# A change to a kernel

A Trainium2 kernel in Tile for eight cores. Each change is traced through the code before it is run; then its result is given, and at the end why.

## The inputs

From the reference program:

~~~python
kernel_name = 'mk_recurrent_d1_jaxref_r8_1856e0'
~~~

The reference program's inputs, by name, type and shape, before any split over the cores:

~~~text
L0_attn_x: bfloat16 [2, 1024, 512]
L0_attn_w_qkv: bfloat16 [1536, 512]
L0_attn_b_qkv: bfloat16 [1536]
L0_attn_w_out: bfloat16 [512, 512]
L0_attn_b_out: bfloat16 [512]
L0_ffn_w_gate: bfloat16 [8, 170, 64]
L0_ffn_w_up: bfloat16 [8, 170, 64]
L0_ffn_w_down: bfloat16 [8, 64, 170]
~~~

## The kernel

This version passes the check below.

~~~python
import numpy as np
import ml_dtypes
import concourse.bass as bass
import concourse.tile as tile
from concourse import mybir
from concourse.masks import make_identity
BF = mybir.dt.bfloat16
F32 = mybir.dt.float32
AF = mybir.ActivationFunctionType
ALU = mybir.AluOpType
AX = mybir.AxisListType
def input_shard_spec():
    return {"L0_attn_x": ("core_a", None, None)}
def _oct_struct():
    triples = [(1, 2, 3), (1, 4, 5), (1, 7, 6), (2, 4, 6), (2, 5, 7), (3, 4, 7), (3, 6, 5)]
    s = np.zeros((8, 8, 8), np.int64)
    s[0, 0, 0] = 1
    for i in range(1, 8):
        s[0, i, i] = 1
        s[i, 0, i] = 1
        s[i, i, 0] = -1
    for a, b, c in triples:
        for x, y, z in ((a, b, c), (b, c, a), (c, a, b)):
            s[x, y, z] = 1
            s[y, x, z] = -1
    return s
OCT = _oct_struct()
def _sign(i, k):
    return int(OCT[i ^ k, i, k])
def _tables():
    bf = ml_dtypes.bfloat16
    pos = np.arange(1024, dtype=np.float64)
    kal = np.zeros((4, 5, 4, 2, 1024), np.float32)
    qal = np.zeros((4, 5, 4, 2, 1024), np.float32)
    for r in range(4):
        for g in range(2):
            for j in range(4):
                v = (2.0 ** (-(8 * r + 2 * j + g + 1) / 4.0)) * pos
                a1 = v.astype(bf).astype(np.float64)
                a2 = (v - a1).astype(bf).astype(np.float64)
                a3 = (v - a1 - a2).astype(bf).astype(np.float64)
                kal[r, 0, j, g] = 1.0
                kal[r, 1, j, g] = a1
                kal[r, 2, j, g] = a2
                kal[r, 3, j, g] = a3
                kal[r, 4, j, g] = 1.0
                qal[r, 1:4, j, g] = 1.0
                qal[r, 4, j, g] = -v
    signs = np.zeros((128, 4), np.float32)
    for v, (s0, s1) in enumerate(((1, 1), (1, -1), (-1, 1), (-1, -1))):
        signs[:64, v] = s0
        signs[64:, v] = s1
    mk = np.zeros((128, 2, 128), np.float32)
    for p in range(128):
        mk[p, 0, p + 1 :] = -1e30
        mk[p, 1, :p] = -1e30
    return kal.astype(bf), qal.astype(bf), signs, mk.astype(bf)
VAR = {(1, 1): 0, (1, -1): 1, (-1, 1): 2, (-1, -1): 3}
def kernel(tc, ins, outs):
    nc = tc.nc
    x = ins["L0_attn_x"]
    wqkv = ins["L0_attn_w_qkv"]
    bqkv = ins["L0_attn_b_qkv"]
    wout = ins["L0_attn_w_out"]
    bout = ins["L0_attn_b_out"]
    wg, wu, wd = ins["L0_ffn_w_gate"], ins["L0_ffn_w_up"], ins["L0_ffn_w_down"]
    out = outs[0]
    kal_np, qal_np, signs_np, mk_np = _tables()
    t_kal = nc.inline_tensor(kal_np, name="t_kal")
    t_qal = nc.inline_tensor(qal_np, name="t_qal")
    t_signs = nc.inline_tensor(signs_np, name="t_signs")
    t_mk = nc.inline_tensor(mk_np, name="t_mk")
    groups = [list(range(8))]
    with (
        tc.sbuf_pool(name="const", bufs=1) as cp,
        tc.sbuf_pool(name="work", bufs=2) as wp,
        tc.sbuf_pool(name="pexp", bufs=6) as pp,
        tc.psum_pool(name="ps_s", bufs=3) as ps_s,
        tc.psum_pool(name="ps_st", bufs=2) as ps_st,
        tc.psum_pool(name="ps_o", bufs=1) as ps_o,
        tc.psum_pool(name="ps_m", bufs=2) as ps_m,
    ):
        pid = nc.sync.partition_id()
        r4 = pid % 4
        gpid = nc.gpsimd.partition_id()
        gr4 = gpid % 4
        tb4 = nc.tensor.partition_id() // 4 * 4
        xt = cp.tile([128, 8, 512], BF, name="xt")
        xv = x[0].rearrange("(t p) d -> p t d", p=128)
        nc.sync.dma_start(out=xt[:, 0:2], in_=xv[:, 0:2])
        nc.scalar.dma_start(out=xt[:, 2:4], in_=xv[:, 2:4])
        wq3 = cp.tile([128, 3, 512], BF, name="wq3")
        nc.sync.dma_start(
            out=wq3[:], in_=wqkv.rearrange("(k r) c -> r k c", k=3)[bass.ds(r4 * 128, 128)]
        )
        nc.scalar.dma_start(out=xt[:, 4:6], in_=xv[:, 4:6])
        nc.scalar.dma_start(out=xt[:, 6:8], in_=xv[:, 6:8])
        b3 = cp.tile([128, 3, 1], BF, name="b3")
        nc.sync.dma_start(
            out=b3[:], in_=bqkv.rearrange("(k r o) -> r k o", k=3, o=1)[bass.ds(r4 * 128, 128)]
        )
        mk = cp.tile([128, 2, 128], BF, name="mk")
        nc.sync.dma_start(out=mk[:], in_=t_mk[:])
        ident = cp.tile([128, 128], BF, name="ident")
        eps = cp.tile([128, 1], F32, name="eps")
        nc.gpsimd.memset(eps[:], 1e-5)
        warm = cp.tile([128, 1], F32, name="warm")
        nc.scalar.activation(warm[:], eps[:], AF.Sqrt)
        make_identity(nc, ident[:])
        kaug = cp.tile([128, 2, 1024], BF, name="kaug")
        nc.gpsimd.memset(kaug[:].rearrange("p g q -> p (g q)").bitcast(F32), 0.0)
        qp = cp.tile([128, 2, 4, 1024], BF, name="qp")
        nc.gpsimd.memset(qp[:].rearrange("p g j q -> p (g j q)").bitcast(F32), 0.0)
        nc.gpsimd.dma_start(
            out=kaug[0:20], in_=t_kal[bass.ds(gr4, 1)].rearrange("o r j g q -> (o r j) g q")
        )
        for j in range(4):
            nc.gpsimd.dma_start(
                out=qp[j : 17 + j : 4, :, j],
                in_=t_qal[bass.ds(gr4, 1)].rearrange("o r j g q -> (o r) j g q")[:, j],
            )
        wgu = cp.tile([85, 2, 2, 8, 64], BF, name="wgu")
        for m, w in enumerate((wg, wu)):
            for h in range(2):
                nc.scalar.dma_start(out=wgu[:, m, h], in_=w.rearrange("j (h p) d -> h p j d", h=2)[h])
        wdn = cp.tile([128, 4, 170], BF, name="wdn")
        nc.scalar.dma_start(out=wdn[:], in_=wd.rearrange("(t j) d o -> (j d) t o", j=2))
        signs = cp.tile([128, 4], F32, name="signs")
        nc.sync.dma_start(out=signs[:], in_=t_signs[:])
        wo = cp.tile([128, 4, 512], BF, name="wo")
        nc.sync.dma_start(out=wo[:], in_=wout.rearrange("(t p) c -> p t c", p=128))
        xo = cp.tile([128, 2, 512], BF, name="xo")
        for h in range(2):
            nc.sync.dma_start(out=xo[:, h], in_=x[0, bass.ds(512 * h + r4 * 128, 128), :])
        bo = cp.tile([128, 512], BF, name="bo")
        nc.gpsimd.memset(bo[:].bitcast(F32), 0.0)
        nc.sync.dma_start(out=bo[0:1, :], in_=bout.rearrange("(o c) -> o c", o=1))
        ones_f = cp.tile([128, 128], F32, name="ones_f")
        nc.gpsimd.memset(ones_f[:], 1.0)
        ones_r = cp.tile([128, 128], BF, name="ones_r")
        nc.gpsimd.memset(ones_r[:], 0.0)
        nc.gpsimd.memset(ones_r[0:1, :], 1.0)
        mt = cp.tile([128, 8, 2, 128], BF, name="mt")
        nc.gpsimd.memset(mt[:].rearrange("p t g c -> p (t g c)").bitcast(F32), 0.0)
        vv = cp.tile([128, 8, 8, 18], BF, name="vv")
        nc.gpsimd.memset(vv[:, :, :, 16:18], 1.0)
        zeros = cp.tile([128, 128], BF, name="zeros")
        nc.gpsimd.memset(zeros[:], 0.0)
        bias = cp.tile([128, 3], F32, name="bias")
        def st_tile(shape, dt):
            return ps_st.tile(shape, dt, name="st", tag="st")
        def s_tile(shape, dt):
            return ps_s.tile(shape, dt, name="s", tag="s")
        def m_tile(shape, dt):
            return ps_m.tile(shape, dt, name="m", tag="m")
        rr = [0]
        def h_tile(shape, dt):
            rr[0] ^= 1
            return (s_tile if rr[0] else st_tile)(shape, dt)
        mv = cp.tile([128, 8, 2], F32, name="mv")
        rstd = cp.tile([128, 8], F32, name="rstd")
        nmr = cp.tile([128, 8], F32, name="nmr")
        xn = cp.tile([128, 8, 512], BF, name="xn")
        xnT = cp.tile([128, 4, 1024], BF, name="xnT")
        xoT = cp.tile([128, 4, 4, 256], BF, name="xoT")
        def ln(ts, eng):
            for t in ts:
                st6 = wp.tile([128, 6], F32, name="st6", tag="st6", bufs=4)
                nc.vector.bn_stats(out=st6[:], in_=xt[:, t])
                nc.vector.bn_aggr(out=mv[:, t], in_=st6[:])
            a, b = ts[0], ts[-1] + 1
            sd = wp.tile([128, b - a], F32, name="sd", tag="sd")
            nc.scalar.activation(sd[:], mv[:, a:b, 1], AF.Sqrt, bias=eps[:])
            nc.vector.reciprocal(rstd[:, a:b], sd[:])
            nc.vector.scalar_tensor_tensor(
                out=nmr[:, a:b], in0=mv[:, a:b, 0], scalar=-1.0, in1=rstd[:, a:b], op0=ALU.mult, op1=ALU.mult
            )
            for t in ts:
                eng.tensor_scalar(
                    xn[:, t], xt[:, t], rstd[:, t : t + 1], nmr[:, t : t + 1], op0=ALU.mult, op1=ALU.add
                )
        def xT(t):
            ps = s_tile([128, 2, 4, 128], BF)
            for u in range(2):
                for c in range(4):
                    nc.tensor.transpose(ps[:, u, c], xn[:, t + u, 128 * c : 128 * c + 128], ident[:])
            return ps
        wqkT = cp.tile([128, 2, 4, 128], BF, name="wqkT")
        wvT = cp.tile([128, 4, 128], BF, name="wvT")
        perm = ident[:].rearrange("p (j g d) -> p g d j", j=4, g=2)
        for kind in (1, 0):
            ps = h_tile([128, 4, 128], F32)
            for c in range(4):
                nc.tensor.matmul(
                    ps[:, c].rearrange("p (g d j) -> p g d j", g=2, j=4), wq3[:, kind, 128 * c : 128 * c + 128], perm,
                    start=True, stop=True,
                )
            nc.scalar.copy(wqkT[:, kind], ps[:])
        permc = cp.tile([128, 128], BF, name="permc")
        nc.vector.tensor_copy(permc[:].rearrange("p (g d j) -> p g d j", g=2, j=4), perm)
        ps = h_tile([128, 2], F32)
        nc.tensor.matmul(ps[:], permc[:], b3[:, 0:2].rearrange("p k o -> p (k o)"), start=True, stop=True)
        nc.scalar.copy(bias[:, 0:2], ps[:])
        nc.gpsimd.tensor_copy(bias[:, 2:3], b3[:, 2])
        ps = h_tile([128, 4, 128], BF)
        for c in range(4):
            nc.tensor.transpose(ps[:, c], wq3[:, 2, 128 * c : 128 * c + 128], ident[:])
        nc.scalar.copy(wvT[:], ps[:])
        qd = cp.tile([128, 2, 1024], BF, name="qd")
        def proj(hf):
            cs = slice(512 * hf, 512 * hf + 512)
            for kind in (1, 0):
                ps = h_tile([128, 512], F32)
                for c in range(4):
                    nc.tensor.matmul(ps[:], wqkT[:, kind, c], xnT[:, c, cs], start=(c == 0), stop=(c == 3))
                for g in range(2):
                    gs = slice(64 * g, 64 * g + 64)
                    if kind == 1:
                        nc.scalar.activation(kaug[64:128, g, cs], ps[gs], AF.Identity, bias=bias[gs, 1:2])
                    else:
                        nc.vector.tensor_scalar(
                            qd[64:128, g, cs], ps[gs], bias[gs, 0:1], 0.25, op0=ALU.add, op1=ALU.mult
                        )
            for j in range(4):
                eng = (nc.sync, nc.gpsimd, nc.scalar, nc.sync)[j]
                eng.dma_start(out=qp[64 + j : 128 : 4, :, j, cs], in_=qd[64 + j : 128 : 4, :, cs])
            ps = h_tile([128, 4, 128], F32)
            for u in range(4):
                t = 4 * hf + u
                for c in range(4):
                    nc.tensor.matmul(
                        ps[:, u], xnT[:, c, 128 * t : 128 * t + 128], wvT[:, c], start=(c == 0), stop=(c == 3)
                    )
            nc.scalar.copy(
                vv[:, 4 * hf : 4 * hf + 4, :, 0:16], ps[:].rearrange("p u (h d) -> p u h d", h=8)
            )
        def turn(t, eng):
            ps = xT(t)
            eng(xnT[:, :, 128 * t : 128 * t + 256].rearrange("p c (u q) -> p u c q", u=2), ps[:])
        def own_dma(hf):
            nc.sync.dma_start(
                out=xoT[:, :, 0, 128 * hf : 128 * hf + 128], in_=xnT[:, :, bass.ds(512 * hf + r4 * 128, 128)]
            )
        sums = cp.tile([128, 3], F32, name="sums")
        nc.gpsimd.memset(sums[:], 0.0)
        junk = cp.tile([128, 1024], BF, name="junk")
        mean = cp.tile([128, 3], F32, name="mean")
        thr = cp.tile([128, 3], F32, name="thr")
        nthr = cp.tile([128, 3], F32, name="nthr")
        prod = cp.tile([128, 2], F32, name="prod")
        zhalf = prod[:, 1:2]
        tgu = cp.tile([85, 2, 2, 512], BF, name="tgu")
        wgu_f = wgu[:].rearrange("p m h j d -> p m h (j d)")
        tdn = cp.tile([128, 4, 170], BF, name="tdn")
        tT = cp.tile([128, 4, 2, 2, 170], BF, name="tT")
        aD = cp.tile([85, 2, 4, 512], BF, name="aD")
        woT = cp.tile([128, 4, 512], BF, name="woT")
        def ternary(dst, src, m, np_):
            tmp = wp.tile(list(src.shape), BF, name="tern", tag="tern")
            nc.vector.tensor_scalar(tmp[:], src, nthr[0:np_, m : m + 1], None, op0=ALU.is_lt)
            nc.vector.scalar_tensor_tensor(
                out=dst, in0=src, scalar=thr[0:np_, m : m + 1], in1=tmp[:], op0=ALU.is_gt, op1=ALU.subtract
            )
        def absums():
            for m in range(2):
                nc.scalar.activation(
                    junk[0:85], wgu[:, m].rearrange("p h j d -> p (h j d)"), AF.Abs, accum_out=sums[0:85, m : m + 1]
                )
            nc.scalar.activation(
                junk[:, 0:680], wdn[:].rearrange("p t o -> p (t o)"), AF.Abs, accum_out=sums[:, 2:3]
            )
        def scales():
            ps = m_tile([128, 3], F32)
            nc.tensor.matmul(ps[:], ones_f[:], sums[:], start=True, stop=True)
            nc.vector.tensor_scalar(mean[:], ps[:], 1.0 / 87040.0, None, op0=ALU.mult)
            nc.vector.tensor_scalar(thr[:], mean[:], 0.5, None, op0=ALU.mult)
            nc.vector.tensor_scalar(nthr[:], mean[:], -0.5, None, op0=ALU.mult)
            nc.vector.tensor_mul(prod[:, 0:1], mean[:, 0:1], mean[:, 1:2])
            nc.vector.scalar_tensor_tensor(
                out=prod[:, 1:2], in0=prod[:, 0:1], scalar=0.25, in1=mean[:, 2:3], op0=ALU.mult, op1=ALU.mult
            )
            for m in range(2):
                ternary(tgu[:, m], wgu_f[:, m], m, 85)
            ternary(tdn[:], wdn[:], 2, 128)
        def prep():
            for v in range(1, 4):
                nc.gpsimd.tensor_scalar(
                    xoT[:, :, v], xoT[:, :, 0], signs[:, v : v + 1], 1.0, op0=ALU.mult, op1=ALU.mult
                )
            for m in range(2):
                ps = m_tile([128, 4, 2, 86], BF)
                for jp in range(4):
                    for h in range(2):
                        nc.tensor.transpose(
                            ps[:, jp, h, 0:85], tgu[:, m, h, 128 * jp : 128 * jp + 128], ident[0:85, 0:85]
                        )
                nc.vector.tensor_copy(
                    tT[:, :, 0, m].rearrange("p j (h o) -> p j h o", h=2), ps[:, :, :, 0:85]
                )
                yield
            nc.sync.dma_start(out=tT[0:64, :, 1], in_=tT[64:128, :, 0])
            nc.sync.dma_start(out=tT[64:128, :, 1], in_=tT[0:64, :, 0])
            for c2 in range(2):
                ps = m_tile([128, 2, 4, 128], BF)
                for u in range(2):
                    c = 2 * c2 + u
                    for t in range(4):
                        nc.tensor.transpose(ps[:, u, t], wo[:, t, 128 * c : 128 * c + 128], ident[:])
                psf = ps[:].rearrange("p u t c -> p u (t c)")
                (nc.vector.tensor_copy if c2 == 0 else nc.scalar.copy)(woT[:, 2 * c2 : 2 * c2 + 2], psf)
                yield
            ps = m_tile([85, 2, 4, 128], BF)
            for h in range(2):
                for t in range(4):
                    nc.tensor.transpose(ps[:, h, t], tdn[:, t, 85 * h : 85 * h + 85], ident[:])
            psf = ps[:].rearrange("p h t c -> p h (t c)")
            nc.vector.tensor_copy(aD[:, :, 0], psf)
            nc.scalar.mul(aD[:, :, 1], psf, -1.0)
            nc.gpsimd.tensor_copy(aD[:, :, 2:4], aD[:, :, 0:2])
            yield
        ln([0, 1], nc.vector)
        turn(0, nc.vector.tensor_copy)
        ln([2, 3], nc.vector)
        turn(2, nc.scalar.copy)
        absums()
        proj(0)
        own_dma(0)
        ln([4, 5], nc.vector)
        ln([6, 7], nc.vector)
        nc.scalar.activation(warm[:], eps[:], AF.Exp)
        scales()
        turn(4, nc.vector.tensor_copy)
        turn(6, nc.scalar.copy)
        proj(1)
        own_dma(1)
        gout = cp.tile([128, 2, 512], F32, name="gout")
        hbs = [cp.tile([128, 8, 170], BF, name=f"hb{t}") for t in range(2)]
        hTs = [cp.tile([85, 16, 128], BF, name=f"hT{t}") for t in range(2)]
        def gate(tt, k):
            ps = m_tile([128, 2, 170], F32)
            for c in range(4):
                J = (2 * c) ^ k
                v = VAR[(_sign(2 * c, k), _sign(2 * c + 1, k))]
                nc.tensor.matmul(
                    ps[:], xoT[:, c, v, 128 * tt : 128 * tt + 128], tT[:, J // 2, J % 2],
                    start=(c == 0), stop=(c == 3),
                )
            th = wp.tile([128, 170], F32, name="th", tag="th")
            nc.scalar.activation(th[:], ps[:, 0], AF.Tanh, scale=thr[:, 0:1])
            gu = wp.tile([128, 2, 170], F32, name="gu", tag="gu")
            nc.scalar.copy(gu[:], ps[:])
            pr = wp.tile([128, 170], F32, name="pr", tag="pr")
            nc.gpsimd.tensor_mul(pr[:], gu[:, 0], gu[:, 1])
            pt_ = wp.tile([128, 170], F32, name="pt_", tag="pt_")
            nc.gpsimd.tensor_mul(pt_[:], pr[:], th[:])
            nc.gpsimd.tensor_add(hbs[tt][:, k], pt_[:], pr[:])
        def hturn(tt, q):
            ps = m_tile([85, 8, 128], BF)
            for u in range(8):
                nc.tensor.transpose(
                    ps[:, u], hbs[tt][:].rearrange("p k (h o) -> p (k h) o", h=2)[:, 8 * q + u], ident[:]
                )
            nc.vector.tensor_copy(hTs[tt][:, 8 * q : 8 * q + 8], ps[:])
        def down(tt, kk):
            ps = m_tile([128, 128], F32)
            n = 0
            for i in range(8):
                k0, k1 = 2 * kk, 2 * kk + 1
                j0, j1 = i ^ k0, i ^ k1
                b0 = j0 + (0 if _sign(i, k0) > 0 else 8)
                b1 = j1 + (0 if _sign(i, k1) > 0 else 8)
                while b1 < b0:
                    b1 += 16
                for h in range(2):
                    rhs = aD[:, h].rearrange("p s c -> p (s c)")
                    step = b1 - b0
                    rhs = rhs.rearrange("p (b d) -> p b d", d=64)[:, b0 : b1 + 1 : step]
                    nc.tensor.matmul(
                        ps[:].rearrange("p (a d) -> p a d", a=2), hTs[tt][:, 2 * i + h], rhs,
                        start=(n == 0), stop=(n == 15),
                    )
                    n += 1
            tz = wp.tile([128, 128], F32, name="tz", tag="tz")
            nc.scalar.activation(tz[:], ps[:], AF.Tanh, scale=zhalf)
            zc = wp.tile([128, 128], F32, name="zc", tag="zc")
            nc.scalar.mul(zc[:], ps[:], zhalf)
            nc.gpsimd.tensor_mul(tz[:], tz[:], zc[:])
            nc.gpsimd.tensor_add(gout[:, tt, 128 * kk : 128 * kk + 128], tz[:], zc[:])
        def ffn_pieces():
            A, B = 1, 0
            P = [(gate, A, k) for k in range(5)] + [(hturn, A, 0)] + [(gate, A, k) for k in range(5, 8)]
            P += [(gate, B, 0), (hturn, A, 1), (gate, B, 1)]
            P += [(down, A, 0), (gate, B, 2), (down, A, 1), (gate, B, 3), (down, A, 2), (gate, B, 4), (down, A, 3)]
            P += [(hturn, B, 0), (gate, B, 5), (gate, B, 6), (gate, B, 7)]
            P += [None, (hturn, B, 1), (down, B, 0), (down, B, 1), (down, B, 2), (down, B, 3)]
            return P
        osend = [cp.tile([128, 8, 128], BF, name=f"osend{h}") for h in range(2)]
        orecv = [cp.tile([128, 8, 128], BF, name=f"orecv{h}") for h in range(2)]
        def max_pieces(c):
            return [(u, ch, j) for u in range(2) for ch in range(1 if c < 2 else 2) for j in range(4)]
        def s_width(c, u, ch):
            return min(128 * (2 * c + u + 1) - 512 * ch, 512)
        def s_piece(c, g, u, ch, j):
            qt = 2 * c + u
            n = s_width(c, u, ch)
            ps = s_tile([128, 512], F32)
            nc.tensor.matmul(
                ps[:, 0:n], qp[:, g, j, 128 * qt : 128 * qt + 128], kaug[:, g, 512 * ch : 512 * ch + n],
                start=True, stop=128 * qt - 512 * ch >= n, skip_group_check=True,
            )
            return ps
        def s_mask(c, u, ch, ps):
            diag = 128 * (2 * c + u) - 512 * ch
            if diag < 512:
                nc.tensor.matmul(
                    ps[:, diag : diag + 128], ident[:], mk[:, 0], start=False, stop=True, skip_group_check=True
                )
        pms = {}
        def s_max(c, g, u, ch, j, ps):
            n = s_width(c, u, ch)
            qt = 2 * c + u
            if c < 2:
                nc.vector.tensor_reduce(
                    out=mt[:, qt, g, j : j + 1], in_=ps[:, 0:n], axis=AX.X, op=ALU.max, negate=True
                )
                return
            if (c, g) not in pms:
                pms[c, g] = wp.tile([128, 2, 4, 2], F32, name="pm", tag="pm")
            nc.vector.tensor_reduce(
                out=pms[c, g][:, u, j, ch : ch + 1], in_=ps[:, 0:n], axis=AX.X, op=ALU.max
            )
        def max_combine(c, g):
            if c >= 2:
                nc.vector.tensor_reduce(
                    out=mt[:, 2 * c : 2 * c + 2, g, 0:4],
                    in_=pms[c, g][:], axis=AX.X, op=ALU.max, negate=True,
                )
        def max_post(c, g):
            ps = m_tile([128, 2, 128], BF)
            for u in range(2):
                nc.tensor.transpose(ps[:, u], mt[:, 2 * c + u, g], ident[:])
            mr = wp.tile([4, 256], BF, name="mr", tag="mr")
            nc.vector.tensor_copy(mr[:], ps[0:4].rearrange("p u q -> p (u q)"))
            for j in range(4):
                eng = nc.sync if j % 2 == 0 else nc.gpsimd
                eng.dma_start(out=qp[j : j + 1, g, j, 256 * c : 256 * c + 256], in_=mr[j : j + 1])
        def st_unit(c, g, j, kp):
            ps = st_tile([128, 512], F32)
            for kk in range(2):
                kb = 2 * kp + kk
                q0 = 256 * c + (128 if (kp == c and kk == 1) else 0)
                n = 256 * (c + 1) - q0
                nc.tensor.matmul(
                    ps[:, 256 * kk : 256 * kk + n], kaug[:, g, 128 * kb : 128 * kb + 128],
                    qp[:, g, j, q0 : q0 + n], start=(kk == 0), stop=(kp < c), skip_group_check=True,
                )
            return ps
        def st_exp(c, g, j, kp, ps):
            w = 512 if kp < c else 384
            if kp == c:
                for kk in range(2):
                    nc.tensor.matmul(
                        ps[:, 256 * kk : 256 * kk + 128], ident[:], mk[:, 1], start=False, stop=True,
                        skip_group_check=True,
                    )
            pt = pp.tile([128, 512], BF, name="pt", tag="pt")
            nc.scalar.activation(pt[:, 0:w], ps[:, 0:w], AF.Exp)
            return pt
        def pv(c, g, j, kp, pt, ops):
            for kk in range(2):
                kb = 2 * kp + kk
                for u in range(1 if (kp == c and kk == 1) else 0, 2):
                    col = 256 * kk + (0 if (kp == c and kk == 1) else 128 * u)
                    nc.tensor.matmul(
                        ops[:, u, 2 * j + g, 0:17], pt[:, col : col + 128], vv[:, kb, 2 * j + g, 0:17],
                        start=False, stop=False, skip_group_check=True,
                    )
        def norm_chunk(c, ops):
            rc = wp.tile([128, 2, 8, 1], F32, name="rc", tag="rc")
            nc.vector.reciprocal(rc[:], ops[:, :, :, 16:17])
            on = wp.tile([128, 2, 8, 16], BF, name="on", tag="on")
            nc.vector.tensor_mul(on[:], ops[:, :, :, 0:16], rc[:].to_broadcast([128, 2, 8, 16]))
            return on
        def send_chunk(c, on):
            h, s = c // 2, 2 * (c % 2)
            ps = m_tile([128, 2, 128], BF)
            for u in range(2):
                nc.tensor.transpose(ps[:, u], on[:, u].rearrange("p h d -> p (h d)"), ident[:])
            nc.vector.tensor_scalar(osend[h][:, s : s + 2], ps[:], bias[:, 2:3], None, op0=ALU.add)
            nc.scalar.activation(osend[h][:, s + 4 : s + 6], ps[:], AF.Identity, bias=bias[:, 2:3])
        def exchange_half(h):
            with tc.collective(replica_groups=groups, shared_outs=[orecv[h][:]], sems=1) as cc:
                (recv,) = cc.sems
                inc = cc.remote_dma_broadcast_einops(
                    orecv[h][:], osend[h][:], remote_sem=recv, rearrange="R p S f -> S p R f"
                )
                cc.wait_inc(recv, inc, acquire=[orecv[h][:]])
        def finish_half(h, parts):
            n = 512 // parts
            for i in range(parts):
                cs = slice(n * i, n * i + n)
                ps = m_tile([128, n], F32)
                nc.tensor.matmul(ps[:], ones_r[:], bo[:, cs], start=True, stop=False)
                for R in range(4):
                    nc.tensor.matmul(
                        ps[:], orecv[h][:, bass.ds(tb4 + R, 1)].rearrange("p o f -> p (o f)"), woT[:, R, cs],
                        start=False, stop=(R == 3),
                    )
                sg = wp.tile([128, n], F32, name="sg", tag="sg")
                nc.vector.tensor_mul(sg[:], ps[:], gout[:, h, cs])
                yo = cp.tile([128, n], BF, name=f"yown{h}{i}")
                ya = cp.tile([128, 8, n], BF, name=f"yall{h}{i}")
                nc.vector.tensor_add(yo[:], sg[:], xo[:, h, cs])
                with tc.collective(replica_groups=groups, shared_outs=[ya[:]], sems=1) as cc:
                    (recv,) = cc.sems
                    inc = cc.remote_dma_broadcast_einops(ya[:], yo[:], remote_sem=recv, repeat="R p f -> S p R f")
                    cc.wait_inc(recv, inc, acquire=[ya[:]])
                for b in range(2):
                    eng = nc.sync if b == 0 else nc.scalar
                    eng.dma_start(
                        out=out[b, 512 * h : 512 * h + 512, cs].rearrange("(r p) d -> p r d", p=128),
                        in_=ya[:, 4 * b : 4 * b + 4],
                    )
        def fill_gen():
            yield from prep()
            for p in ffn_pieces():
                if p is not None:
                    p[0](*p[1:])
                yield
        order = (0, 2, 3, 1)
        steps = [(c, g) for c in order for g in range(2)]
        units = [(c, g, j, kp) for c, g in steps for kp in range(c + 1) for j in range(4)]
        pieces = [(c, g) + p for c, g in steps for p in max_pieces(c)]
        cum_u, cum_p = [0], [0]
        for c, g in steps:
            cum_u.append(cum_u[-1] + 4 * (c + 1))
            cum_p.append(cum_p[-1] + len(max_pieces(c)))
        LEAD = 3
        marks = [(max(cum_u[n] - LEAD, 0), cum_p[n + 1]) for n in range(len(steps))]
        n_piece = 0
        def piece_target(i):
            prev = (0, cum_p[1])
            for a, p in marks[1:]:
                if i < a:
                    return prev[1] + -(-(p - prev[1]) * (i - prev[0] + 1) // (a - prev[0]))
                prev = (a, p)
            return prev[1]
        def run_pieces(upto):
            nonlocal_piece = state["piece"]
            while nonlocal_piece < upto:
                c, g, u, ch, j = pieces[nonlocal_piece]
                ps = s_piece(c, g, u, ch, j)
                s_mask(c, u, ch, ps)
                s_max(c, g, u, ch, j, ps)
                if (u, ch, j) == max_pieces(c)[-1]:
                    max_combine(c, g)
                    max_post(c, g)
                nonlocal_piece += 1
            state["piece"] = nonlocal_piece
        state = {"piece": 0, "filled": 0}
        run_pieces(cum_p[1])
        fill = fill_gen()
        n_fill = 36
        opss = {}
        pend, sends = [], []
        def do_pv(c, g, j, kp, pt):
            if c not in opss:
                opss[c] = ps_o.tile([128, 2, 8, 17], F32, name="ops", tag="ops")
                nc.tensor.matmul(
                    opss[c][:].rearrange("p a b d -> p (a b d)"), zeros[:], bo[:, 0:272], start=True, stop=False,
                    skip_group_check=True,
                )
            pv(c, g, j, kp, pt, opss[c])
            if (g, j, kp) == (1, 3, c):
                sends.append((c, norm_chunk(c, opss[c])))
        def do_send():
            c, on = sends.pop(0)
            send_chunk(c, on)
            if c == 3:
                exchange_half(1)
            if c == 1:
                exchange_half(0)
        def unit_step(i, un):
            pt = st_exp(*un, st_unit(*un))
            run_pieces(piece_target(i))
            while sends:
                do_send()
            while pend:
                u, p = pend.pop(0)
                do_pv(*u, p)
            pend.append((un, pt))
            want = 2 * (i + 1) if i < 8 else 16 + (i - 7) * 20 // 50
            while state["filled"] < min(want, n_fill):
                next(fill, None)
                state["filled"] += 1
            if i == len(units) - 5:
                finish_half(1, 1)
        n_auto = len(units) - 14
        for i, un in enumerate(units[:n_auto]):
            unit_step(i, un)
        manual = tc.manual_schedule(engines={mybir.EngineType.PE})
        manual.__enter__()
        for i, un in enumerate(units[n_auto:]):
            unit_step(n_auto + i, un)
        for u, p in pend:
            do_pv(*u, p)
        while sends:
            do_send()
        finish_half(0, 2)
        manual.__exit__(None, None, None)
~~~

## The check

Each version is built for the chip and then run in the instruction-level simulator with its race detector on. The run must end, and the outputs must be finite and agree with the reference within bounds. A version can fail by a data race, a semaphore race, a deadlock, NaN or inf, wrong values, a read of memory that it has not written, or a refusal by the build. The simulator fills memory that was never written with NaN and refuses most reads of bytes that still belong to an earlier tile. Tile gives a tile its slot at its first write; tiles of one tag take their slots in the order in which the code first writes them, while other ready work may be reordered; a deadlock over slots is found when the kernel is built. The race detector takes semaphore waits and drains, with what follows from them, as order. Queue order serves between TensorE's matmuls and transposes, except in the row-tile case below; on another engine it does not order a compute instruction's write after an earlier compute instruction's read, whatever the distance. It also counts as data races, when nothing orders them, two engines on one PSUM bank and 32-partition quadrant, reads included; two matmuls from different row tiles of one tiling mode into one bank and quadrant; and two Pool instructions in which different Q7 cores both read or both write the same 16 partitions, the cores being counted from each operand's start partition. A wait on an engine's compute instruction covers its earlier compute instructions. Most reads of SBUF or PSUM bytes last written under another tensor's name are refused, padding included.

## Change 1, to the kernel above

~~~diff
--- before.py
+++ after.py
@@ -127,14 +127,6 @@
         nc.scalar.dma_start(out=wdn[:], in_=wd.rearrange("(t j) d o -> (j d) t o", j=2))
         signs = cp.tile([128, 4], F32, name="signs")
         nc.sync.dma_start(out=signs[:], in_=t_signs[:])
-        wo = cp.tile([128, 4, 512], BF, name="wo")
-        nc.sync.dma_start(out=wo[:], in_=wout.rearrange("(t p) c -> p t c", p=128))
-        xo = cp.tile([128, 2, 512], BF, name="xo")
-        for h in range(2):
-            nc.sync.dma_start(out=xo[:, h], in_=x[0, bass.ds(512 * h + r4 * 128, 128), :])
-        bo = cp.tile([128, 512], BF, name="bo")
-        nc.gpsimd.memset(bo[:].bitcast(F32), 0.0)
-        nc.sync.dma_start(out=bo[0:1, :], in_=bout.rearrange("(o c) -> o c", o=1))
         ones_f = cp.tile([128, 128], F32, name="ones_f")
         nc.gpsimd.memset(ones_f[:], 1.0)
         ones_r = cp.tile([128, 128], BF, name="ones_r")
@@ -325,9 +317,17 @@
         absums()
         proj(0)
         own_dma(0)
+        wo = cp.tile([128, 4, 512], BF, name="wo")
+        nc.sync.dma_start(out=wo[:], in_=wout.rearrange("(t p) c -> p t c", p=128))
+        xo = cp.tile([128, 2, 512], BF, name="xo")
+        for h in range(2):
+            nc.sync.dma_start(out=xo[:, h], in_=x[0, bass.ds(512 * h + r4 * 128, 128), :])
+        bo = cp.tile([128, 512], BF, name="bo")
+        nc.gpsimd.memset(bo[:].bitcast(F32), 0.0)
+        nc.sync.dma_start(out=bo[0:1, :], in_=bout.rearrange("(o c) -> o c", o=1))
         ln([4, 5], nc.vector)
         ln([6, 7], nc.vector)
-        nc.scalar.activation(warm[:], eps[:], AF.Exp)
+        nc.scalar.activation(warm[:], rstd[:, 7:8], AF.Exp)
         scales()
         turn(4, nc.vector.tensor_copy)
         turn(6, nc.scalar.copy)
@@ -435,15 +435,17 @@
                     out=mt[:, 2 * c : 2 * c + 2, g, 0:4],
                     in_=pms[c, g][:], axis=AX.X, op=ALU.max, negate=True,
                 )
+        def diag_rows(g, c):
+            ap = qp[0:4, g, 0, 256 * c : 256 * c + 256]
+            (step, n), cols = ap.ap
+            return bass.AP(ap.tensor, ap.offset, [(step + 1024, n), cols])
         def max_post(c, g):
             ps = m_tile([128, 2, 128], BF)
             for u in range(2):
                 nc.tensor.transpose(ps[:, u], mt[:, 2 * c + u, g], ident[:])
             mr = wp.tile([4, 256], BF, name="mr", tag="mr")
             nc.vector.tensor_copy(mr[:], ps[0:4].rearrange("p u q -> p (u q)"))
-            for j in range(4):
-                eng = nc.sync if j % 2 == 0 else nc.gpsimd
-                eng.dma_start(out=qp[j : j + 1, g, j, 256 * c : 256 * c + 256], in_=mr[j : j + 1])
+            nc.sync.dma_start(out=diag_rows(g, c), in_=mr[:])
         def st_unit(c, g, j, kp):
             ps = st_tile([128, 512], F32)
             for kk in range(2):
@@ -535,7 +537,7 @@
         for c, g in steps:
             cum_u.append(cum_u[-1] + 4 * (c + 1))
             cum_p.append(cum_p[-1] + len(max_pieces(c)))
-        LEAD = 3
+        LEAD = 6
         marks = [(max(cum_u[n] - LEAD, 0), cum_p[n + 1]) for n in range(len(steps))]
         n_piece = 0
         def piece_target(i):
@@ -593,7 +595,7 @@
             while state["filled"] < min(want, n_fill):
                 next(fill, None)
                 state["filled"] += 1
-            if i == len(units) - 5:
+            if i == len(units) - 8:
                 finish_half(1, 1)
         n_auto = len(units) - 14
         for i, un in enumerate(units[:n_auto]):
~~~

### Trace

1. The hunks, in order.
 - Removed near the top: tiles `wo`, `xo`, `bo` (bufs=1 pool `const`), their sync DMAs and the Pool memset of `bo`.
 - The same block is added after `own_dma(0)`. The warm activation's input changes from `eps[:]` to `rstd[:, 7:8]`.
 - `diag_rows` is added. The four row DMAs of `max_post` (sync and gpsimd, one per j) become one sync DMA into a hand-built pattern on `qp`, from `mr`.
 - `LEAD` goes from 3 to 6, which changes `marks` and the interleaving of pieces using tags `s`, `m`, `pm`, `mr`.
 - `finish_half(1, 1)` moves from `i == len(units) - 5` to `- 8`. It uses tag `m`, `yown10`, `yall10` and a collective.

2. The moved tiles: is any read before its new writer? `wo` is read only in `prep()`, a generator first advanced inside `unit_step`. `xo` is read only in `finish_half`. `bo` is read in `do_pv` (`bo[:, 0:272]`) and in `finish_half`. All three are called after `run_pieces(cum_p[1])`, far below the new place. No function called between the old and new places names them. The names are bound in `kernel` before the closures run. `bo` is zeroed over all 128 partitions, then row 0 is loaded over it. That is a write after a write on one tile, which Tile tracks. Shapes and pool are unchanged, so the space sum does not move.

3. The warm activation: are the bytes of `rstd[:, 7:8]` written? `ln([6, 7])` has a=6, b=8 and writes `rstd[:, 6:8]` by reciprocal, just above. The value is one over sqrt(var + 1e-5), so at most about 316. Exp of 316 would overflow fp32, but that needs variance near zero. A row of 512 drawn inputs has no such variance unless the inputs are tiny, and `warm` is never read. The ACT operand is a legal [128,1] fp32 SBUF read. The new read also ties the Exp behind the last Sqrt, so its purpose is clear. Closed, subject to ordinary input scale.

4. `diag_rows`: what does it address? `qp` is [128, 2, 4, 1024], so one row is 8192 elements. The slice `qp[0:4, g, 0, 256c:256c+256]` drops its two integer indices, as `ps[:, c].rearrange("p (g d j) -> ...")` in the kernel shows such indices do. This leaves [[8192, 4], [1, 256]], and the unpacking into two entries works. The new step is 9216. For g=1, c=2 the offset is 4096 + 512 = 4608. Row j then lies at 4608 + 9216·j:
 - j=0: partition 0, element 4608.
 - j=1: 13824 = 8192 + 5632, partition 1, element 5632 = 4096 + 1024 + 512.
 - j=3: 32256 = 3·8192 + 7680, partition 3, element 7680 = 4096 + 3072 + 512.
 These are exactly `qp[j, g, j, 512:768]`. The largest end, for g=1, c=3, j=3, is 4096 + 3072 + 768 + 256 = 8192, just the row's end, so no row runs over. Source `mr` is [4, 256] bf16, the same shape and dtype, so there is no cast and HWDGE is legal.

5. Is a diagonal dim 0 allowed? The SBUF page of the Trainium skill demands a step of exactly one row of a compute engine's operand, and this operand belongs to a DMA. The DMA page warns of two cases: later dims that step partitions, and runs past the row's end. Here the partition comes from dim 0 and the later dim is a unit run inside the row, so neither warned case applies. The DMA slices `qp[64 + j : 128 : 4, ...]` already show a DMA dim 0 of more than one row. A step with an intra-row remainder is a different thing, and the Trainium skill does not say how it is treated. As a byte address, partition stride plus 2048 bytes is a plain constant step. This remains the main uncertainty.

6. Are the neighbours of this write ordered? `st_unit` reads `qp[:, g, j, q0:...]` for each j. `s_piece` of the same (c, g) reads those columns before. Both are TensorE accesses to the same tile, and Tile derives RAW and WAR from access patterns. If the tracker took the pattern as the column range of j=0 only, reads for j=1..3 would be unordered. If it uses flat extents or a bounding box, they wait. The code does not show which. The data dependency from `s_max` through `mt`, the transpose and `mr` already puts the DMA after all of this step's s matmuls. The later `st_unit` needs the RAW edge. The removed DMAs carried waits on `mr` and `qp`, which the single DMA needs too. Tag `mr` has 2 buffers, each released by one DMA.

7. `LEAD = 6`: steps are (0,0),(0,1),(2,0),(2,1),(3,0),(3,1),(1,0),(1,1), with cum_u = 0,4,8,20,32,48,64,72,80 and cum_p = 0,8,16,32,48,64,80,88,96. The marks start at 0,0,2,14,26,42,58,66. Does `piece_target` divide by zero? At i=0 the first mark has a=0, `0 < 0` is false, and prev becomes (0,16). Then i < 2 gives 16 + ceil(16·1/2) = 24. At i=1 it gives 32. At i=13 it gives 32 + 16·12/12 = 48, and at i=25 it gives 64. The divisor a − prev[0] is reached only when prev[0] ≤ i < a, so it is positive. At i=57 the target is 88, at i=65 it is 96, and from i=66 it returns 96.

8. Do the pieces of each step precede its units? Step (0,1) begins at unit 4 and its pieces end at i=0. Step (2,0) begins at 8 and they end at i=1. Step (1,1) begins at 72 and they end at i=65. Always earlier. Do earlier pieces read anything not ready? They need `qp` and `kaug`, complete after `proj(1)`. `s_piece` must see row j still zero for its own columns. Only its own `max_post` writes them, after the last piece.

9. Slots: tag `pm` has 2 buffers and steps use it one at a time, in order. Each `m` tile in `max_post` is transposed, copied and released in one call. `s` tiles are masked and reduced before the next. No tile of these tags is held across a call that needs the same tag to advance. `ops` has one buffer and its order is unchanged. No slot cycle.

10. `finish_half(1, 1)` now runs at i = 72. The last c=3 unit is 63. Its `do_pv` runs at i=64, which appends to `sends`, and `do_send` at i=65 runs `send_chunk(3)` and `exchange_half(1)`. Chunk 2 was sent earlier, so `osend[1]` is full. So 72 is after 65, and `orecv[1]` has its producer.
 `gout[:, 1]` needs `down(1, 0..3)`. Fill items are 5 from `prep` plus 19 up to `down(A, 3)`, giving 24. `want` reaches 24 at i=27. Closed.

11. The manual PE section starts at unit 66, so the matmuls of `finish_half(1,1)` sit in code order at 72 and wait for every core's exchange. Those exchanges come from code at 65, needing no later PE work on any core, so the wait always ends. `exchange_half(0)` comes after the loop on all cores alike, so the collective order is the same everywhere. The `m` tile [128,512] fp32 fills one bank and is released by the multiply.

12. Everything but the diagonal DMA closes from the code. That access names the same bytes as the four DMAs it replaces, within the row and in DMA form. The risk left is how the builder, tracker or simulator takes a dim 0 step of 9216: a refusal, or a missed dependency on j=1..3. Nothing printed shows either, so a pass is the forecast. The line that closes it best is `[(step + 1024, n), cols]`, which lands exactly on `qp[j, g, j]`.

Verdict before the run: it passes the check (chance of passing: 69 in 100).

### Result

The version read memory that it had not written, or went out of bounds.

~~~text
concourse.bass_interp.WorkerFailure: Worker process crashed during simulation: 1 (exit code 1), 2 (exit code 1), 3 (exit code 1), 4 (exit code 1), 5 (exit code 1), 6 (exit code 1), 7 (exit code 1), 8 (exit code 1)
Worker 1 raised ValueError: qp_143: access pattern [[9216, 4], [1, 256]] at element offset 0, with 2-byte elements, spans bytes [0, 55808) of each partition, counted from the tensor's first byte there, but the tensor's bytes there are [0, 16384). On trn2 a run past the end does not wrap into the next partition: it lands on whatever is allocated after the tensor in the same one. Keep the access inside the tensor, or allocate one tensor that covers the whole range
(The other workers' errors are in this exception's `raised`, and on stderr.)
~~~

## Trying a fix

The message refuses the pattern `[[9216, 4], [1, 256]]` on `qp`: it counts dim 0 inside one partition. The arithmetic is (3·9216 + 256)·2 = 55808 bytes, against a row of 2·4·1024·2 = 16384. One row of `qp` is 8192 elements, and `(step + 1024, n)` in `diag_rows` makes 9216, which is no whole number of rows, so it cannot be a partition step. The first call, g=0 and c=0, gives the printed offset 0. No other printed pattern is hand-built. A repair can put row j of the maxima in block j with a dim 0 step of one row. A rectangular [4, 4, 256] write does this in one DMA if its off-diagonal blocks are zero. Those blocks of `qp` are zero already, so masking `mr` with `ident` keeps the single sync DMA the change wanted.

~~~diff
--- before.py
+++ after.py
@@ -436,15 +436,14 @@
                     in_=pms[c, g][:], axis=AX.X, op=ALU.max, negate=True,
                 )
-        def diag_rows(g, c):
-            ap = qp[0:4, g, 0, 256 * c : 256 * c + 256]
-            (step, n), cols = ap.ap
-            return bass.AP(ap.tensor, ap.offset, [(step + 1024, n), cols])
         def max_post(c, g):
             ps = m_tile([128, 2, 128], BF)
             for u in range(2):
                 nc.tensor.transpose(ps[:, u], mt[:, 2 * c + u, g], ident[:])
-            mr = wp.tile([4, 256], BF, name="mr", tag="mr")
-            nc.vector.tensor_copy(mr[:], ps[0:4].rearrange("p u q -> p (u q)"))
-            nc.sync.dma_start(out=diag_rows(g, c), in_=mr[:])
+            mr = wp.tile([4, 4, 256], BF, name="mr", tag="mr")
+            for j in range(4):
+                nc.vector.tensor_mul(
+                    mr[:, j], ps[0:4].rearrange("p u q -> p (u q)"), ident[0:4, j : j + 1].to_broadcast([4, 256])
+                )
+            nc.sync.dma_start(out=qp[0:4, g, :, 256 * c : 256 * c + 256], in_=mr[:])
         def st_unit(c, g, j, kp):
             ps = st_tile([128, 512], F32)
~~~

The destination now steps whole rows and stays within each one. Multiplying by 1 keeps the bf16 maxima exact, and the finite off-diagonal values become signed zeros, which add nothing to the scores. Both multiply inputs start at partition 0, and only one lies in PSUM. The two `mr` slots grow by 1536 bytes each, which should fit. The remaining risk is a fault hidden so far in `LEAD = 6` or in the earlier `finish_half(1, 1)`. Chance of passing: 85 in 100.

The patched version passed the check.

The run confirms that the rectangular write clears the refusal and gives right values, though the patched version was not run on a chip. It cures the fault: dim 0 of this DMA on `qp` now steps exactly one row. The single sync DMA stays. The price is four vector multiplies where one copy stood, larger `mr` slots, and zeros rewritten off the diagonal. `LEAD = 6` and the earlier `finish_half(1, 1)` passed only together with the rest.

## Why change 1 failed

The rule, as the simulator's check applies it: a DMA's dim 0 moves through partitions only by whole rows of the tensor. Any other step runs along one partition and must stay inside the tensor there. Before the change, each of the four DMAs named one partition, `qp[j : j + 1, ...]`, so no dim 0 step was taken and the row index j stood only in the offset.

A chip is likely harmed as well. The message says such a run on trn2 lands on whatever is allocated next, and the Trainium skill's DMA page reports that for hand-built SBUF patterns past a row's end. No chip run of this pattern is shown.

The trace in hindsight. Steps 4 and 5 went wrong. Step 4 turned flat offsets into partition and element by dividing by the row, and concluded that no row runs over. That reading holds for a dim 0 that steps whole rows, and was stretched to one with a remainder. Step 5 rightly set aside the first of the DMA page's two warnings, but the second, about a hand-built pattern that runs past its tensor inside a partition, is the one that applies. Adding up the full extent within one partition would have shown it.

The slices cited as precedent, `qp[64 + j : 128 : 4, ...]`, step 4 whole rows and so say nothing about a remainder.

Step 5 did name this as the main uncertainty, and step 12 named a refusal as a risk and still forecast a pass. Step 12 also repeated the false claim of step 4, that the access "names the same bytes as the four DMAs it replaces, within the row". The schedule numbers in steps 7, 8 and 10 recount correctly, and the patched version keeps `LEAD = 6`, the moved block and the earlier `finish_half(1, 1)`.

To carry over. When a change hand-builds a DMA pattern on an SBUF tile, check that dim 0 steps whole rows. Whatever the step, the later dims, counted from the pattern's offset in the row, must stay inside the tile's row. If dim 0 leaves a remainder, its own span counts there too, and even a pattern that fits does not reach the other partitions.
